# A change to a kernel

A Trainium2 kernel in Tile. Each change is traced through the code before it is run; then its result is given, and at the end why.

## The inputs

The reference program's inputs, by name, type and shape:

~~~text
x: float32 [128, 64, 128]
ctx_1024: float32 [128, 64, 128]
mask_1xS2_if1: int32 [1, 64]
L0_xattn_ln1_g: float32 [128]
L0_xattn_ln1_b: float32 [128]
L0_xattn_w_qkv: float32 [384, 128]
L0_xattn_w_prj1: float32 [128, 128]
L0_xattn_b_prj1: float32 [128]
L0_xattn_ln2_g: float32 [128]
L0_xattn_ln2_b: float32 [128]
L0_xattn_w_q: float32 [128, 128]
L0_xattn_w_kv: float32 [256, 128]
L0_xattn_w_prj2: float32 [128, 128]
L0_xattn_b_prj2: float32 [128]
L0_xattn_ln3_g: float32 [128]
L0_xattn_ln3_b: float32 [128]
L0_xattn_w_fc1: float32 [512, 128]
L0_xattn_b_fc1: float32 [512]
L0_xattn_w_fc2: float32 [128, 512]
L0_xattn_b_fc2: float32 [128]
L1_xattn_norm_w: float32 [128]
L1_xattn_Wq: float32 [128, 128]
L1_xattn_Wkv: float32 [256, 128]
L1_xattn_Wo: float32 [128, 128]
L2_xattn_Wqkv: float32 [128, 384]
L2_xattn_Wo1: float32 [128, 128]
L2_xattn_bo1: float32 [128]
L2_xattn_g1: float32 [128]
L2_xattn_b1: float32 [128]
L2_xattn_Wq: float32 [128, 128]
L2_xattn_Wk: float32 [128, 128]
L2_xattn_Wv: float32 [128, 128]
L2_xattn_Wo2: float32 [128, 128]
L2_xattn_bo2: float32 [128]
L2_xattn_g2: float32 [128]
L2_xattn_b2: float32 [128]
L2_xattn_W1: float32 [128, 512]
L2_xattn_bf1: float32 [512]
L2_xattn_W2: float32 [512, 128]
L2_xattn_bf2: float32 [128]
L2_xattn_g3: float32 [128]
L2_xattn_b3: float32 [128]
L3_xattn_Wqkv: float32 [128, 384]
L3_xattn_bqkv: float32 [384]
L3_xattn_Wos: float32 [128, 128]
L3_xattn_bos: float32 [128]
L3_xattn_Wq: float32 [128, 128]
L3_xattn_bq: float32 [128]
L3_xattn_Wkv: float32 [128, 256]
L3_xattn_bkv: float32 [256]
L3_xattn_Woc: float32 [128, 128]
L3_xattn_boc: float32 [128]
L3_xattn_W1: float32 [128, 512]
L3_xattn_b1: float32 [512]
L3_xattn_W2: float32 [512, 128]
L3_xattn_b2: float32 [128]
~~~

## The kernel

This version passes the check below.

~~~python
import heapq
from contextlib import ExitStack
import numpy as np
import concourse.bass as bass
import concourse.tile as tile
from concourse import mybir
from concourse._compat import with_exitstack
from concourse.masks import make_identity
F32 = mybir.dt.float32
BF16 = mybir.dt.bfloat16
I32 = mybir.dt.int32
AF = mybir.ActivationFunctionType
ALU = mybir.AluOpType
AX = mybir.AxisListType
P = 128
SEQ = 64
HEADS = 16
HD = 8
NT = 4
GT = NT * P
GB = GT // SEQ
NJ = HEADS // 2
HID = 512
NC4 = HID // P
SCALE = HD ** -0.5
NEG = 2.0 ** 100
VW = HD + 1
STEPS = 8
H_, M_, L_ = 0, 1, 2
PAIRS = [(H_, H_), (M_, H_), (H_, M_), (M_, M_), (L_, H_), (H_, L_)]
NSTACK = 16 * len(PAIRS)
R_PAD = NSTACK
R_MAX = NSTACK + 1
NROWS = NSTACK + 5
A_W = dict(wq=(0, 128), wk=(128, 128), wv=(256, 128), wo=(384, 128), wqr=(512, 128), wkr=(640, 128))
M_W = dict(fc1=(0, 512), fc2=(512, 512))
COLS = ["L0_ln1_g", "L0_ln1_b", "L0_ln2_g", "L0_ln2_b", "L0_ln3_g", "L0_ln3_b", "L1_norm_w",
        "L2_g1", "L2_b1", "L2_g2", "L2_b2", "L3_bq1", "L3_bk1", "L3_bv1", "L3_bq2", "L3_bk2", "L3_bv2",
        *[f"L{n}_bf1_{c}" for n in (0, 2, 3) for c in range(NC4)]]
ROWS = ["L0_bo1", "L0_bo2", "L0_bf2", "L2_bo1", "L2_g1", "L2_b1", "L2_bo2", "L2_g2", "L2_b2", "L2_bf2",
        "L2_g3", "L2_b3", "L3_bo1", "L3_bo2", "L3_bf2"]
K_HALF, K_COS, K_SIN, K_CAUSAL, K_CAUSAL_T, K_WIDTH = 0, 2, 66, 130, 194, 258
@with_exitstack
def kernel_body(ctx, tc, x, ctxT, mask, wa, wm, cols, rows, consts, out):
    nc = tc.nc
    ng = x.shape[0] // GT
    cp = ctx.enter_context(tc.tile_pool(name="const", bufs=1))
    p2 = ctx.enter_context(tc.tile_pool(name="p2", bufs=2))
    p3 = ctx.enter_context(tc.tile_pool(name="p3", bufs=3))
    pa = ctx.enter_context(tc.tile_pool(name="pa", bufs=5))
    ps_s = ctx.enter_context(tc.tile_pool(name="ps_s", bufs=2, space=bass.MemoryType.PSUM))
    ps_t = ctx.enter_context(tc.tile_pool(name="ps_t", bufs=2, space=bass.MemoryType.PSUM))
    ps_v = ctx.enter_context(tc.tile_pool(name="ps_v", bufs=2, space=bass.MemoryType.PSUM))
    ps_m = ctx.enter_context(tc.tile_pool(name="ps_m", bufs=2, space=bass.MemoryType.PSUM))
    x_dram = x.rearrange("(g t p) d -> g p t d", t=NT, p=P)
    out_dram = out.rearrange("(g t p) d -> g p t d", t=NT, p=P)
    xs = [cp.tile([P, NT, P], F32, tag=f"x{g}", name=f"x{g}") for g in range(ng)]
    col_sb = cp.tile([P, len(COLS)], F32, tag="cols", name="col_sb")
    row_sb = cp.tile([P, len(ROWS) * P], F32, tag="rows", name="row_sb")
    const_sb = cp.tile([P, K_WIDTH], F32, tag="consts", name="const_sb")
    mask_i = cp.tile([P, SEQ], I32, tag="mask_i", name="mask_i")
    maskT_i = cp.tile([P, 1], I32, tag="maskT_i", name="maskT_i")
    for g in range(3):
        nc.sync.dma_start(xs[g], x_dram[g])
    nc.scalar.dma_start(const_sb, consts)
    nc.scalar.dma_start(col_sb, cols)
    nc.scalar.dma_start(mask_i, mask.to_broadcast([P, SEQ]))
    for b in range(2):
        nc.scalar.dma_start(maskT_i[b * SEQ:(b + 1) * SEQ, :], mask.rearrange("o k -> k o"))
    nc.scalar.dma_start(row_sb, rows.to_broadcast([P, len(ROWS) * P]))
    def col(name):
        i = COLS.index(name)
        return col_sb[:, i:i + 1]
    def row(name):
        i = ROWS.index(name)
        return row_sb[:, i * P:(i + 1) * P].unsqueeze(1).to_broadcast([P, NT, P])
    ident = cp.tile([P, P], F32, tag="ident", name="ident")
    make_identity(nc, ident)
    identb = cp.tile([P, P], BF16, tag="identb", name="identb")
    nc.vector.tensor_copy(identb, ident)
    nhalf = cp.tile([P, NT], F32, tag="nhalf", name="nhalf")
    nc.gpsimd.memset(nhalf, -0.5)
    half_row = const_sb[:, K_HALF:K_HALF + 2]
    causal = const_sb[:, K_CAUSAL:K_CAUSAL + SEQ]
    causal_t = const_sb[:, K_CAUSAL_T:K_CAUSAL_T + SEQ]
    rope_cos = const_sb[:, K_COS:K_COS + SEQ].unsqueeze(1).to_broadcast([P, GB, SEQ])
    rope_sin = const_sb[:, K_SIN:K_SIN + SEQ].unsqueeze(1).to_broadcast([P, GB, SEQ])
    def masked(name, m):
        t = cp.tile([P, SEQ], BF16, tag=name, name=name)
        nc.vector.tensor_scalar(t, m, 1.0, NEG, ALU.subtract, ALU.mult)
        return t
    pad = cp.tile([P, SEQ], F32, tag="pad", name="pad")
    nc.vector.tensor_copy(pad, mask_i)
    pad_t = cp.tile([P, 1], F32, tag="pad_t", name="pad_t")
    nc.vector.tensor_copy(pad_t, maskT_i)
    self_m = cp.tile([P, SEQ], F32, tag="self_m", name="self_m")
    nc.vector.tensor_mul(self_m, causal, pad)
    self_mt = cp.tile([P, SEQ], F32, tag="self_mt", name="self_mt")
    nc.vector.tensor_scalar(self_mt, causal_t, pad_t[:, 0:1], None, ALU.mult)
    masks = dict(causal=(masked("causal_n", causal), masked("causal_nt", causal_t)),
                 self=(masked("self_n", self_m), masked("self_nt", self_mt)))
    pad_n = masked("pad_n", pad)
    qks = []
    for i in range(3):
        t = cp.tile([NROWS, NJ, 2, GT], BF16, tag=f"qk{i}", name=f"qk{i}")
        nc.vector.memset(t[R_PAD:NROWS], 0.0)
        qks.append(t)
    kbds = []
    ones = cp.tile([P, SEQ], BF16, tag="ones", name="ones")
    nc.vector.memset(ones, 1.0)
    n_kbd = 6
    for i in range(n_kbd):
        t = cp.tile([NROWS, NJ * 2, 2, SEQ], BF16, tag=f"kbd{i}", name=f"kbd{i}")
        for e in range(2):
            nc.vector.tensor_scalar(
                t[R_PAD:NROWS, :, e, :], ones[R_PAD:NROWS].unsqueeze(1).to_broadcast([5, NJ * 2, SEQ]),
                half_row[R_PAD:NROWS, e:e + 1], None, ALU.mult,
            )
            nc.vector.tensor_copy(
                t[R_PAD:R_MAX, :, e, :], pad_n[R_PAD:R_MAX].unsqueeze(1).to_broadcast([1, NJ * 2, SEQ])
            )
        kbds.append(t)
    pad_on = [False] * 3
    vbds = []
    for i in range(2):
        v = cp.tile([P, NT, 2, NJ, 2, VW], F32, tag=f"vbd{i}", name=f"vbd{i}")
        nc.gpsimd.memset(v, 0.0)
        flat = v.rearrange("p t b j e d -> p (t b j) e d")
        nc.gpsimd.memset(flat[0:SEQ, :, 0, HD:VW], 1.0)
        nc.gpsimd.memset(flat[SEQ:P, :, 1, HD:VW], 1.0)
        vbds.append(v)
    for g in range(3, ng):
        nc.scalar.dma_start(xs[g], x_dram[g])
    def normalized(xg, eps, rms=False):
        st = p2.tile([P, NT, 6], F32, tag="st", name="st")
        mv = p2.tile([P, NT, 2], F32, tag="mv", name="mv")
        rstd = p2.tile([P, NT], F32, tag="rstd", name="rstd")
        nmr = p2.tile([P, NT], F32, tag="nmr", name="nmr") if not rms else None
        xn = p2.tile([P, NT, P], F32, tag="xn", name="xn")
        for t in range(NT):
            nc.vector.bn_stats(st[:, t, :], xg[:, t, :])
        for t in range(NT):
            nc.vector.bn_aggr(mv[:, t, :], st[:, t, :])
        if rms:
            nc.gpsimd.tensor_tensor(rstd, mv[:, :, 0], mv[:, :, 0], ALU.mult)
            nc.gpsimd.tensor_tensor(rstd, rstd, mv[:, :, 1], ALU.add)
            nc.gpsimd.tensor_scalar(rstd, rstd, eps, None, ALU.add)
        else:
            nc.gpsimd.tensor_scalar(rstd, mv[:, :, 1], eps, None, ALU.add)
        nc.gpsimd.tensor_tensor(rstd, rstd, nhalf, ALU.pow)
        if not rms:
            nc.gpsimd.tensor_tensor(nmr, mv[:, :, 0], rstd, ALU.mult)
            nc.gpsimd.tensor_scalar(nmr, nmr, -1.0, None, ALU.mult)
        yield 2
        for t in range(NT):
            nc.scalar.activation(
                xn[:, t, :], xg[:, t, :], AF.Identity, scale=rstd[:, t:t + 1],
                bias=0.0 if rms else nmr[:, t:t + 1],
            )
        return xn
    def transposed(src, scale=None, bias=None, tag="hT"):
        pt = ps_m.tile([P, NT, P], F32, tag="m", name="pt")
        for t in range(NT):
            nc.tensor.transpose(pt[:, t, :], src[:, t, :], ident)
        yield 1
        hT = (p3 if tag == "hT" else p2).tile([P, GT], F32, tag=tag, name=tag)
        nc.scalar.activation(
            hT, pt.rearrange("p t d -> p (t d)"), AF.Identity, scale=1.0 if scale is None else scale,
            bias=0.0 if bias is None else bias,
        )
        return hT
    def affine(xg, xn, g, b):
        nc.gpsimd.tensor_tensor(xg, xn, row(g), ALU.mult)
        nc.gpsimd.tensor_tensor(xg, xg, row(b), ALU.add)
    def hidden(s, g):
        xg = xs[g]
        norm = s["norm"]
        if norm is None:
            yield 4
            return (yield from transposed(xg))
        if norm == "post_ln":
            xn = yield from normalized(xg, s["post_eps"])
            affine(xg, xn, s["g"], s["b"])
            yield 3
        else:
            yield 4
        xn = yield from normalized(xg, s["eps"], rms=norm == "rms")
        yield 1
        if norm == "post":
            affine(xg, xn, s["g"], s["b"])
        g, b = (col(s[k]) if k in s and norm != "post_ln" else None for k in "gb")
        return (yield from transposed(xn, g, b))
    def project(w, src):
        pm = ps_m.tile([P, GT], F32, tag="m", name="pm")
        nc.tensor.matmul(pm, w, src, start=True, stop=True)
        return pm
    def wt(s, name):
        start, width = (M_W if "act" in s else A_W)[name]
        return s["w"][:, start:start + width]
    def load_weights(s):
        i = s["slot"]
        if "act" in s:
            s["w"] = p2.tile([P, 2 * HID], F32, tag="wm", name="wm")
            nc.gpsimd.dma_start(s["w"], wm[i])
        else:
            s["w"] = p2.tile([P, 6 * P], F32, tag="wa", name="wa")
            n = (6 if s.get("rope") else 4) * P
            nc.gpsimd.dma_start(s["w"][:, :n], wa[i, :, :n])
    def pieces(s, st, which):
        src = st["hT"] if which == "q" else st["src"]
        w, base = wt(s, "w" + which), 0 if which == "q" else 3
        ph, pm, pl = (st["pc"][:, base + i, :] for i in range(3))
        a = project(w, src)
        yield 1
        if s.get("rope"):
            by_seq = lambda v: v.rearrange("p (b k) -> p b k", k=SEQ)
            t = p2.tile([P, GT], F32, tag="rope_t", name="rope_t")
            u = p2.tile([P, GT], F32, tag="rope_u", name="rope_u")
            nc.vector.tensor_tensor(by_seq(t), by_seq(a), rope_cos, ALU.mult)
            turned = project(wt(s, "w" + which + "r"), src)
            yield 1
            nc.vector.tensor_tensor(by_seq(u), by_seq(turned), rope_sin, ALU.mult)
            nc.gpsimd.tensor_tensor(t, t, u, ALU.add)
            yield 1
            nc.scalar.copy(ph, t)
            r = p2.tile([P, GT], F32, tag="r", name="r")
            nc.gpsimd.tensor_tensor(r, t, ph, ALU.subtract)
            yield 1
        else:
            b = col(s["b" + which]) if "b" + which in s else None
            r = p2.tile([P, GT], F32, tag="r", name="r")
            if b is None:
                nc.scalar.copy(ph, a)
                nc.vector.tensor_tensor(r, a, ph, ALU.subtract)
            else:
                nc.scalar.activation(ph, a, AF.Identity, bias=b)
                nc.vector.scalar_tensor_tensor(r, a, b, ph, ALU.add, ALU.subtract)
            yield 1
        nc.scalar.copy(pm, r)
        nc.gpsimd.tensor_tensor(pl, r, pm, ALU.subtract)
    def a_hidden(s, g, st):
        if g == 0:
            load_weights(s)
        if s["cross"]:
            c = p3.tile([P, GT], F32, tag="c", name="c")
            nc.sync.dma_start(c, ctxT[:, g * GT:(g + 1) * GT])
        st["hT"] = yield from hidden(s, g)
        st["src"] = c if s["cross"] else st["hT"]
        if "bo" in s:
            nc.gpsimd.tensor_tensor(xs[g], xs[g], row(s["bo"]), ALU.add)
    def a_queries(s, g, st):
        st["pc"] = p2.tile([P, 6, GT], BF16, tag="pc", name="pc")
        yield from pieces(s, st, "q")
    def a_keys(s, g, st):
        yield from pieces(s, st, "k")
    def a_stack(s, g, st):
        n = st["n"]
        qk = st["qk"] = qks[n % 3]
        on = s["mask"] == "cross"
        if on != pad_on[n % 3]:
            nc.vector.memset(qk[R_PAD:R_MAX, :, 0, :], 1.0 if on else 0.0)
            pad_on[n % 3] = on
        for c, (a, b) in enumerate(PAIRS):
            step = 3 + b - a
            nc.sync.dma_start(
                qk[16 * c:16 * c + 16].rearrange("p j e t -> p (j e t)"), st["pc"][:, a:a + step + 1:step, :]
            )
    def a_spread(s, g, st, t):
        n = st["n"]
        kb = kbds[(NT * n + t) % n_kbd]
        st["kb", t] = kb
        k = st["qk"][0:NSTACK, :, 1, t * P:(t + 1) * P].rearrange("p j (b k) -> p j b k", b=2)
        for e in range(2):
            nc.vector.tensor_scalar(
                kb[0:NSTACK, :, e, :].rearrange("p (j b) k -> p j b k", b=2), k, half_row[0:NSTACK, e:e + 1], None,
                ALU.mult,
            )
    def a_values(s, g, st):
        vb = st["vb"] = vbds[st["n"] % 2]
        pv = ps_m.tile([P, NT, NJ, 2, HD], F32, tag="m", name="pv")
        for t in range(NT):
            nc.tensor.matmul(
                pv[:, t].rearrange("p j e d -> p (j e d)"), st["src"][:, t * P:(t + 1) * P], wt(s, "wv"),
                start=True, stop=True,
            )
        yield 1
        for b in range(2):
            for e in range(2):
                nc.scalar.copy(
                    vb[e * SEQ:(e + 1) * SEQ, :, b, :, e, 0:HD], pv[b * SEQ:(b + 1) * SEQ, :, :, e, :]
                )
    def a_scores(s, g, st, i):
        t, jh = divmod(i, 2)
        sc = ps_s.tile([P, 4, 2, SEQ], F32, tag="s", name="sc")
        mask = s["mask"]
        dense = mask in masks
        if dense:
            nc.tensor.matmul(
                sc.rearrange("p j e k -> p (j e k)"), identb,
                masks[mask][0].unsqueeze(1).to_broadcast([P, 8, SEQ]), start=True, stop=False,
            )
        nr = R_MAX if mask == "cross" else NSTACK
        qk, kb = st["qk"], st["kb", t]
        for j4 in range(4):
            j = jh * 4 + j4
            for b in range(2):
                tok = t * P + b * SEQ
                nc.tensor.matmul(
                    sc[b * SEQ:(b + 1) * SEQ, j4].rearrange("p e k -> p (e k)"),
                    qk[0:nr, j, 0, tok:tok + SEQ],
                    kb[0:nr, 2 * j + b].rearrange("p e k -> p (e k)"),
                    start=not dense, stop=not dense or j4 == 3,
                )
        yield 1
        if t % 2 == 0 and jh == 0:
            st["mx"] = p2.tile([P, 2, 16], F32, tag="mx", name="mx")
        nc.vector.tensor_reduce(
            st["mx"][:, t % 2].rearrange("p (e j) -> p j e", e=2)[:, 4 * jh:4 * jh + 4], sc, AX.X, ALU.max
        )
    def a_maxima(s, g, st, tt):
        mx = st["mx"]
        nm = p2.tile([P, 2, 2, 16], BF16, tag="nm", name="nm")
        nc.vector.tensor_scalar(nm[:, :, 0], mx, -1.0, None, ALU.mult)
        nc.vector.scalar_tensor_tensor(nm[:, :, 1], mx, -1.0, nm[:, :, 0], ALU.mult, ALU.subtract)
        yield 1
        pt = ps_m.tile([P, 2, P], BF16, tag="m", name="nmt_ps")
        for t in range(2):
            nc.tensor.transpose(pt[0:32, t], nm[:, t].rearrange("p a m -> p (a m)"), identb)
        yield 1
        nmt = p2.tile([32, 2 * P], BF16, tag="nmt", name="nmt")
        nc.scalar.copy(nmt, pt[0:32].rearrange("p t q -> p (t q)"))
        nc.sync.dma_start(st["qk"][R_MAX:NROWS, :, 0, tt * 2 * P:(tt + 1) * 2 * P], nmt)
    def a_weights(s, g, st, i):
        t, jh = divmod(i, 2)
        sc = ps_t.tile([P, 8, SEQ], F32, tag="t", name="sct")
        mask = s["mask"]
        dense = mask in masks
        if dense:
            nc.tensor.matmul(
                sc.rearrange("p u q -> p (u q)"), identb,
                masks[mask][1].unsqueeze(1).to_broadcast([P, 8, SEQ]), start=True, stop=False,
            )
        qk, kb = st["qk"], st["kb", t]
        for u in range(8):
            j, b = jh * 4 + u // 2, u % 2
            tok = t * P + b * SEQ
            nc.tensor.matmul(
                sc[:, u], kb[0:NROWS, 2 * j + b].rearrange("p e k -> p (e k)"), qk[0:NROWS, j, 0, tok:tok + SEQ],
                start=not dense, stop=not dense or u == 7,
            )
        yield 1
        a = pa.tile([P, 8, SEQ], F32, tag="a", name="a")
        nc.scalar.activation(
            a.rearrange("p u q -> p (u q)"), sc.rearrange("p u q -> p (u q)"), AF.Exp, scale=SCALE
        )
        st["a", i] = a
    def a_average(s, g, st, i):
        t, jh = divmod(i, 2)
        a = st.pop(("a", i))
        if i % 4 == 0:
            st["av"] = ps_v.tile([P, 2, NJ, 2 * VW], F32, tag="v", name="av")
        av = st["av"]
        for u in range(8):
            j, b = jh * 4 + u // 2, u % 2
            nc.tensor.matmul(
                av[b * SEQ:(b + 1) * SEQ, t % 2, j], a[:, u], st["vb"][:, t, b, j].rearrange("p e d -> p (e d)"),
                start=True, stop=True,
            )
        if i % 4 == 3:
            yield 1
            if i == 3:
                st["o"] = p2.tile([P, NT, P], F32, tag="o", name="o")
            r = p2.tile([P, 2 * HEADS], F32, tag="rs", name="rs")
            v3 = av.rearrange("p t j (e d) -> p (t j e) d", d=VW)
            nc.vector.reciprocal(r, v3[:, :, HD])
            nc.vector.tensor_tensor(
                st["o"][:, t - 1:t + 1, :].rearrange("p u (h d) -> p (u h) d", d=HD), v3[:, :, 0:HD],
                r.unsqueeze(2).to_broadcast([P, 2 * HEADS, HD]), ALU.mult,
            )
    def a_turn(s, g, st):
        st["oT"] = yield from transposed(st["o"], bias=col(s["bv"]) if "bv" in s else None, tag="oT")
    def a_out(s, g, st):
        po = ps_m.tile([P, NT, P], F32, tag="m", name="po")
        for t in range(NT):
            nc.tensor.matmul(po[:, t, :], st["oT"][:, t * P:(t + 1) * P], wt(s, "wo"), start=True, stop=True)
        yield 1
        nc.vector.tensor_tensor(xs[g], po, xs[g], ALU.add)
    def m_hidden(s, g, st):
        if g == 0:
            load_weights(s)
        st["hT"] = yield from hidden(s, g)
        nc.gpsimd.tensor_tensor(xs[g], xs[g], row(s["bf2"]), ALU.add)
    def m_front(s, g, st, c):
        pm = ps_s.tile([P, GT], F32, tag="s", name="pm")
        nc.tensor.matmul(pm, wt(s, "fc1")[:, c * P:(c + 1) * P], st["hT"], start=True, stop=True)
        yield 1
        h = pa.tile([P, GT], F32, tag="a", name="h")
        nc.scalar.activation(h, pm, s["act"], bias=col(f"L{s['layer']}_bf1_{c}"))
        st["h", c] = h
    def m_back(s, g, st, c):
        if c == 0:
            st["po"] = ps_t.tile([P, NT, P], F32, tag="t", name="po")
        h = st.pop(("h", c))
        for t in range(NT):
            nc.tensor.matmul(
                st["po"][:, t, :], h[:, t * P:(t + 1) * P], wt(s, "fc2")[:, c * P:(c + 1) * P],
                start=c == 0 and t == 0, stop=c == NC4 - 1 and t == NT - 1,
            )
    def m_out(s, g, st):
        nc.vector.tensor_tensor(xs[g], st["po"], xs[g], ALU.add)
        if s["last"]:
            nc.sync.dma_start(out_dram[g], xs[g])
    stages = [
        dict(layer=0, cross=False, norm="ln", eps=1e-5, g="L0_ln1_g", b="L0_ln1_b", mask="causal", bo="L0_bo1"),
        dict(layer=0, cross=True, norm="ln", eps=1e-5, g="L0_ln2_g", b="L0_ln2_b", mask=None, bo="L0_bo2"),
        dict(layer=0, act=AF.Gelu, norm="ln", eps=1e-5, g="L0_ln3_g", b="L0_ln3_b", bf2="L0_bf2", last=False),
        dict(layer=1, cross=True, rope=True, norm="rms", eps=1e-6, g="L1_norm_w", mask=None),
        dict(layer=2, cross=False, norm=None, mask="self", bo="L2_bo1"),
        dict(layer=2, cross=True, norm="post", eps=1e-5, g="L2_g1", b="L2_b1", mask="cross", bo="L2_bo2"),
        dict(layer=2, act=AF.Gelu, norm="post", eps=1e-5, g="L2_g2", b="L2_b2", bf2="L2_bf2", last=False),
        dict(layer=3, cross=False, norm="post_ln", post_eps=1e-6, eps=1e-6, g="L2_g3", b="L2_b3", mask=None,
             bq="L3_bq1", bk="L3_bk1", bv="L3_bv1", bo="L3_bo1"),
        dict(layer=3, cross=True, norm="ln", eps=1e-6, mask=None, bq="L3_bq2", bk="L3_bk2", bv="L3_bv2", bo="L3_bo2"),
        dict(layer=3, act=AF.Gelu_apprx_tanh, norm="ln", eps=1e-6, bf2="L3_bf2", last=True),
    ]
    n_attn = n_mlp = 0
    for s in stages:
        if "act" in s:
            s["slot"], n_mlp = n_mlp, n_mlp + 1
        else:
            s["slot"], n_attn = n_attn, n_attn + 1
    attn_plan = [(-26, 9, a_hidden, None), (-16, 9, a_queries, None), (-14, 9, a_keys, None), (-7, 9, a_stack, None),
                 (4, 8, a_values, None), (20, 6, a_turn, None), (22, 6, a_out, None)]
    attn_plan += [(2 * t - 1, 7, a_spread, t) for t in range(NT)]
    attn_plan += [(i, 1, a_scores, i) for i in range(STEPS)]
    attn_plan += [(4 * t + 4, 5, a_maxima, t) for t in range(2)]
    attn_plan += [(9 + i, 2, a_weights, i) for i in range(STEPS)]
    attn_plan += [(11 + i, 3, a_average, i) for i in range(STEPS)]
    mlp_plan = [(-16, 9, m_hidden, None), (11, 6, m_out, None)]
    mlp_plan += [(2 * c, 1, m_front, c) for c in range(NC4)]
    mlp_plan += [(2 * c + 3, 3, m_back, c) for c in range(NC4)]
    events = []
    n = attn = 0
    for s in stages:
        for g in range(ng):
            st = dict(n=attn)
            attn += "act" not in s
            for step, order, part, arg in (mlp_plan if "act" in s else attn_plan):
                args = (s, g, st) if arg is None else (s, g, st, arg)
                heapq.heappush(events, (n * STEPS + step, order, len(events), part, args))
            n += 1
    count = len(events)
    while events:
        step, order, _, part, args = heapq.heappop(events)
        more = part(*args) if args is not None else part
        wait = next(more, None) if more is not None else None
        if wait is not None:
            count += 1
            heapq.heappush(events, (step + wait, order - 10, count, more, None))
ORDER = np.arange(P).reshape(NJ, 2, HD).transpose(1, 2, 0).reshape(-1)
def _tail(a):
    return a.reshape(NC4, P, -1).transpose(1, 0, 2).reshape(P, -1)
def _turned(w):
    return w.reshape(HEADS, 2, HD // 2, -1)[:, ::-1].reshape(P, -1)
def _constants():
    f = np.float32
    hd2 = HD // 2
    inv = (f(1.0) / f(10000.0) ** (np.arange(hd2, dtype=f) / f(hd2))).astype(f)
    ang = (np.arange(SEQ, dtype=f)[None, :] * inv[:, None]).astype(f)
    of = np.arange(P) % HD
    cos = np.cos(ang).astype(f)[of % hd2]
    sin = np.sin(ang).astype(f)[of % hd2] * np.where(of < hd2, f(-1), f(1))[:, None]
    tril = np.tril(np.ones((SEQ, SEQ), f))
    causal, causal_t = np.tile(tril, (2, 1)), np.tile(tril.T, (2, 1))
    row = np.arange(P)
    half_of = np.where(row < NSTACK, row // HD % 2, (row - R_MAX) % 2)
    half = ((half_of[:, None] == np.arange(2)[None, :]) & (row[:, None] != R_PAD)).astype(f)
    return np.ascontiguousarray(
        np.concatenate([half, cos[ORDER], sin[ORDER], causal, causal_t], axis=1).astype(f))
def _arrays(inputs):
    a = {k: np.asarray(v) for k, v in inputs.items()}
    L = [{k[len(f"L{n}_xattn_"):]: v for k, v in a.items() if k.startswith(f"L{n}_xattn_")} for n in range(4)]
    cat = lambda *parts: np.ascontiguousarray(np.concatenate(parts, axis=1))
    o = ORDER
    s0, s2, s3 = L[0]["w_qkv"].T, L[2]["Wqkv"], L[3]["Wqkv"]
    k0, k3 = L[0]["w_kv"].T, L[3]["Wkv"]
    wq, wk, wv = L[1]["Wq"], L[1]["Wkv"][:P], L[1]["Wkv"][P:]
    zero = np.zeros((P, 2 * P), np.float32)
    wa = np.stack([
        cat(s0[:, :P][:, o], s0[:, P:2 * P][:, o], s0[:, 2 * P:], L[0]["w_prj1"].T, zero),
        cat(L[0]["w_q"].T[:, o], k0[:, :P][:, o], k0[:, P:], L[0]["w_prj2"].T, zero),
        cat(wq.T[:, o], wk.T[:, o], wv.T, L[1]["Wo"].T, _turned(wq).T[:, o], _turned(wk).T[:, o]),
        cat(s2[:, :P][:, o], s2[:, P:2 * P][:, o], s2[:, 2 * P:], L[2]["Wo1"], zero),
        cat(L[2]["Wq"][:, o], L[2]["Wk"][:, o], L[2]["Wv"], L[2]["Wo2"], zero),
        cat(s3[:, :P][:, o], s3[:, P:2 * P][:, o], s3[:, 2 * P:], L[3]["Wos"], zero),
        cat(L[3]["Wq"][:, o], k3[:, :P][:, o], k3[:, P:], L[3]["Woc"], zero),
    ])
    wm = np.stack([cat(L[0]["w_fc1"].T, _tail(L[0]["w_fc2"].T)), cat(L[2]["W1"], _tail(L[2]["W2"])),
                   cat(L[3]["W1"], _tail(L[3]["W2"]))])
    v = {f"L0_{k}": L[0][k] for k in ("ln1_g", "ln1_b", "ln2_g", "ln2_b", "ln3_g", "ln3_b")}
    v["L0_bo1"], v["L0_bo2"], v["L0_bf2"] = L[0]["b_prj1"], L[0]["b_prj2"], L[0]["b_fc2"]
    v["L1_norm_w"] = L[1]["norm_w"]
    v |= {f"L2_{k}": L[2][k] for k in ("g1", "b1", "g2", "b2", "g3", "b3", "bo1", "bo2", "bf2")}
    v["L3_bq1"], v["L3_bk1"], v["L3_bv1"] = np.split(L[3]["bqkv"], 3)
    v["L3_bq2"] = L[3]["bq"]
    v["L3_bk2"], v["L3_bv2"] = np.split(L[3]["bkv"], 2)
    v["L3_bo1"], v["L3_bo2"], v["L3_bf2"] = L[3]["bos"], L[3]["boc"], L[3]["b2"]
    for k in ("L3_bq1", "L3_bk1", "L3_bq2", "L3_bk2"):
        v[k] = v[k][ORDER]
    for n, b in ((0, L[0]["b_fc1"]), (2, L[2]["bf1"]), (3, L[3]["b1"])):
        v |= {f"L{n}_bf1_{c}": b[c * P:(c + 1) * P] for c in range(NC4)}
    x = a["x"]
    return {
        "x": np.ascontiguousarray(x.reshape(-1, P)),
        "ctxT": np.ascontiguousarray(a["ctx_1024"].reshape(-1, P).T),
        "mask": np.ascontiguousarray(a["mask_1xS2_if1"]),
        "wa": wa, "wm": wm,
        "cols": np.ascontiguousarray(np.stack([v[k] for k in COLS], axis=1)),
        "rows": np.ascontiguousarray(np.concatenate([v[k] for k in ROWS])[None, :]),
        "consts": _constants(),
    }
def _program(arrays):
    import concourse.bacc as bacc
    nc = bacc.Bacc("TRN2", target_bir_lowering=False, num_devices=1)
    args = [
        nc.dram_tensor(f"in_{k}_dram", v.shape, mybir.dt.from_np(v.dtype), kind="ExternalInput").ap()
        for k, v in arrays.items()
    ]
    args.append(nc.dram_tensor("out_0_dram", arrays["x"].shape, F32, kind="ExternalOutput").ap())
    with tile.TileContext(nc, schedule_with_timeline_sim=True) as tc:
        kernel_body(tc, *args)
    return nc
def kernel(**inputs):
    from concourse.bass_utils import run_bass_kernel_spmd as run
    arrays = _arrays(inputs)
    nc = _program(arrays)
    r = run(nc, [{f"in_{k}_dram": v for k, v in arrays.items()}], core_ids=[0])
    return r.results[0]["out_0_dram"].reshape(inputs["x"].shape)
~~~

## The check

Each version is built for the chip and then run in the instruction-level simulator with its race detector on. The run must end, and the outputs must be finite and agree with the reference within bounds. A version can fail by a data race, a semaphore race, a deadlock, NaN or inf, wrong values, a read of memory that it has not written, or a refusal by the build. The simulator fills memory that was never written with NaN and refuses most reads of bytes that still belong to an earlier tile. Tile gives a tile its slot at its first write; tiles of one tag take their slots in the order in which the code first writes them, while other ready work may be reordered; a deadlock over slots is found when the kernel is built. The race detector takes semaphore waits and drains, with what follows from them, as order. Queue order serves between TensorE's matmuls and transposes, except in the row-tile case below; on another engine it does not order a compute instruction's write after an earlier compute instruction's read, whatever the distance. It also counts as data races, when nothing orders them, two engines on one PSUM bank and 32-partition quadrant, reads included; two matmuls from different row tiles of one tiling mode into one bank and quadrant; and two Pool instructions in which different Q7 cores both read or both write the same 16 partitions, the cores being counted from each operand's start partition. A wait on an engine's compute instruction covers its earlier compute instructions. Most reads of SBUF or PSUM bytes last written under another tensor's name are refused, padding included.

## Change 1, to the kernel above

~~~diff
--- before.py
+++ after.py
@@ -24,7 +24,7 @@
 NC4 = HID // P
 SCALE = HD ** -0.5
 NEG = 2.0 ** 100
-VW = HD + 1
+VW = 2 * HD + 2
 STEPS = 8
 H_, M_, L_ = 0, 1, 2
 PAIRS = [(H_, H_), (M_, H_), (H_, M_), (M_, M_), (L_, H_), (H_, L_)]
@@ -45,12 +45,13 @@
     nc = tc.nc
     ng = x.shape[0] // GT
     cp = ctx.enter_context(tc.tile_pool(name="const", bufs=1))
+    p1 = ctx.enter_context(tc.tile_pool(name="p1", bufs=1))
     p2 = ctx.enter_context(tc.tile_pool(name="p2", bufs=2))
     p3 = ctx.enter_context(tc.tile_pool(name="p3", bufs=3))
     pa = ctx.enter_context(tc.tile_pool(name="pa", bufs=5))
     ps_s = ctx.enter_context(tc.tile_pool(name="ps_s", bufs=2, space=bass.MemoryType.PSUM))
     ps_t = ctx.enter_context(tc.tile_pool(name="ps_t", bufs=2, space=bass.MemoryType.PSUM))
-    ps_v = ctx.enter_context(tc.tile_pool(name="ps_v", bufs=2, space=bass.MemoryType.PSUM))
+    ps_v = ctx.enter_context(tc.tile_pool(name="ps_v", bufs=1, space=bass.MemoryType.PSUM))
     ps_m = ctx.enter_context(tc.tile_pool(name="ps_m", bufs=2, space=bass.MemoryType.PSUM))
     x_dram = x.rearrange("(g t p) d -> g p t d", t=NT, p=P)
     out_dram = out.rearrange("(g t p) d -> g p t d", t=NT, p=P)
@@ -100,35 +101,43 @@
     masks = dict(causal=(masked("causal_n", causal), masked("causal_nt", causal_t)),
                  self=(masked("self_n", self_m), masked("self_nt", self_mt)))
     pad_n = masked("pad_n", pad)
-    qks = []
-    for i in range(3):
-        t = cp.tile([NROWS, NJ, 2, GT], BF16, tag=f"qk{i}", name=f"qk{i}")
-        nc.vector.memset(t[R_PAD:NROWS], 0.0)
-        qks.append(t)
-    kbds = []
     ones = cp.tile([P, SEQ], BF16, tag="ones", name="ones")
     nc.vector.memset(ones, 1.0)
-    n_kbd = 6
-    for i in range(n_kbd):
-        t = cp.tile([NROWS, NJ * 2, 2, SEQ], BF16, tag=f"kbd{i}", name=f"kbd{i}")
+    qss, kss = [], []
+    for i in range(3):
+        t = cp.tile([NROWS, NJ, GT], BF16, tag=f"qs{i}", name=f"qs{i}")
+        nc.vector.memset(t[R_PAD:NROWS], 0.0)
+        qss.append(t)
+        t = cp.tile([NROWS, NJ, GB, 2, SEQ], BF16, tag=f"ks{i}", name=f"ks{i}")
+        flat = t.rearrange("p j b e k -> p (j b) e k")
         for e in range(2):
             nc.vector.tensor_scalar(
-                t[R_PAD:NROWS, :, e, :], ones[R_PAD:NROWS].unsqueeze(1).to_broadcast([5, NJ * 2, SEQ]),
+                flat[R_PAD:NROWS, :, e, :], ones[R_PAD:NROWS].unsqueeze(1).to_broadcast([5, NJ * GB, SEQ]),
                 half_row[R_PAD:NROWS, e:e + 1], None, ALU.mult,
             )
             nc.vector.tensor_copy(
-                t[R_PAD:R_MAX, :, e, :], pad_n[R_PAD:R_MAX].unsqueeze(1).to_broadcast([1, NJ * 2, SEQ])
-            )
-        kbds.append(t)
+                flat[R_PAD:R_MAX, :, e, :], pad_n[R_PAD:R_MAX].unsqueeze(1).to_broadcast([1, NJ * GB, SEQ])
+            )
+        kss.append(t)
     pad_on = [False] * 3
+    spreads = []
+    for i in range(2):
+        t = cp.tile([P, 3, GB, 2, SEQ], BF16, tag=f"spread{i}", name=f"spread{i}")
+        nc.vector.memset(t, 0.0)
+        spreads.append(t)
     vbds = []
     for i in range(2):
-        v = cp.tile([P, NT, 2, NJ, 2, VW], F32, tag=f"vbd{i}", name=f"vbd{i}")
+        v = cp.tile([P, NT, 2, NJ, VW], F32, tag=f"vbd{i}", name=f"vbd{i}")
         nc.gpsimd.memset(v, 0.0)
-        flat = v.rearrange("p t b j e d -> p (t b j) e d")
-        nc.gpsimd.memset(flat[0:SEQ, :, 0, HD:VW], 1.0)
-        nc.gpsimd.memset(flat[SEQ:P, :, 1, HD:VW], 1.0)
+        flat = v.rearrange("p t b j d -> p (t b j) d")
+        for e in range(2):
+            nc.gpsimd.memset(flat[e * SEQ:(e + 1) * SEQ, :, 2 * HD + e:2 * HD + e + 1], 1.0)
         vbds.append(v)
+    avs = []
+    for i in range(2):
+        t = ps_v.tile([P, 2, 2 * P], F32, tag=f"av{i}", name=f"av{i}")
+        nc.vector.memset(t, 0.0)
+        avs.append(t)
     for g in range(3, ng):
         nc.scalar.dma_start(xs[g], x_dram[g])
     def normalized(xg, eps, rms=False):
@@ -200,7 +209,7 @@
     def load_weights(s):
         i = s["slot"]
         if "act" in s:
-            s["w"] = p2.tile([P, 2 * HID], F32, tag="wm", name="wm")
+            s["w"] = p1.tile([P, 2 * HID], F32, tag="wm", name="wm")
             nc.gpsimd.dma_start(s["w"], wm[i])
         else:
             s["w"] = p2.tile([P, 6 * P], F32, tag="wa", name="wa")
@@ -208,14 +217,19 @@
             nc.gpsimd.dma_start(s["w"][:, :n], wa[i, :, :n])
     def pieces(s, st, which):
         src = st["hT"] if which == "q" else st["src"]
-        w, base = wt(s, "w" + which), 0 if which == "q" else 3
-        ph, pm, pl = (st["pc"][:, base + i, :] for i in range(3))
+        w = wt(s, "w" + which)
+        if which == "q":
+            st["pq"] = p2.tile([P, 3, GT], BF16, tag="pq", name="pq")
+            ph, pm, pl = (st["pq"][:, i, :] for i in range(3))
+        else:
+            dense = p2.tile([P, 2, GT], BF16, tag="pk", name="pk")
+            ph, pm = (dense[:, i, :] for i in range(2))
         a = project(w, src)
         yield 1
         if s.get("rope"):
             by_seq = lambda v: v.rearrange("p (b k) -> p b k", k=SEQ)
-            t = p2.tile([P, GT], F32, tag="rope_t", name="rope_t")
-            u = p2.tile([P, GT], F32, tag="rope_u", name="rope_u")
+            t = p1.tile([P, GT], F32, tag="rope_t", name="rope_t")
+            u = p1.tile([P, GT], F32, tag="rope_u", name="rope_u")
             nc.vector.tensor_tensor(by_seq(t), by_seq(a), rope_cos, ALU.mult)
             turned = project(wt(s, "w" + which + "r"), src)
             yield 1
@@ -237,7 +251,19 @@
                 nc.vector.scalar_tensor_tensor(r, a, b, ph, ALU.add, ALU.subtract)
             yield 1
         nc.scalar.copy(pm, r)
-        nc.gpsimd.tensor_tensor(pl, r, pm, ALU.subtract)
+        if which == "q":
+            nc.gpsimd.tensor_tensor(pl, r, pm, ALU.subtract)
+            return
+        by_seq = lambda v: v.rearrange("p (b k) -> p b k", k=SEQ)
+        st["pk"] = spreads[st["n"] % 2]
+        for e in range(2):
+            own = slice(e * SEQ, (e + 1) * SEQ)
+            nc.vector.tensor_copy(st["pk"][own, H_, :, e, :], by_seq(ph[own]))
+        yield 1
+        for e in range(2):
+            own = slice(e * SEQ, (e + 1) * SEQ)
+            nc.vector.tensor_copy(st["pk"][own, M_, :, e, :], by_seq(pm[own]))
+            nc.gpsimd.tensor_tensor(st["pk"][own, L_, :, e, :], by_seq(r[own]), by_seq(pm[own]), ALU.subtract)
     def a_hidden(s, g, st):
         if g == 0:
             load_weights(s)
@@ -249,31 +275,24 @@
         if "bo" in s:
             nc.gpsimd.tensor_tensor(xs[g], xs[g], row(s["bo"]), ALU.add)
     def a_queries(s, g, st):
-        st["pc"] = p2.tile([P, 6, GT], BF16, tag="pc", name="pc")
         yield from pieces(s, st, "q")
     def a_keys(s, g, st):
         yield from pieces(s, st, "k")
-    def a_stack(s, g, st):
+    def a_stack_q(s, g, st):
         n = st["n"]
-        qk = st["qk"] = qks[n % 3]
+        q = st["qs"] = qss[n % 3]
         on = s["mask"] == "cross"
         if on != pad_on[n % 3]:
-            nc.vector.memset(qk[R_PAD:R_MAX, :, 0, :], 1.0 if on else 0.0)
+            nc.vector.memset(q[R_PAD:R_MAX], 1.0 if on else 0.0)
             pad_on[n % 3] = on
-        for c, (a, b) in enumerate(PAIRS):
-            step = 3 + b - a
+        for c, (i, _) in enumerate(PAIRS):
+            nc.sync.dma_start(q[16 * c:16 * c + 16].rearrange("p j t -> p (j t)"), st["pq"][:, i, :])
+    def a_stack_k(s, g, st):
+        k = st["ks"] = kss[st["n"] % 3]
+        for c, (_, i) in enumerate(PAIRS):
             nc.sync.dma_start(
-                qk[16 * c:16 * c + 16].rearrange("p j e t -> p (j e t)"), st["pc"][:, a:a + step + 1:step, :]
-            )
-    def a_spread(s, g, st, t):
-        n = st["n"]
-        kb = kbds[(NT * n + t) % n_kbd]
-        st["kb", t] = kb
-        k = st["qk"][0:NSTACK, :, 1, t * P:(t + 1) * P].rearrange("p j (b k) -> p j b k", b=2)
-        for e in range(2):
-            nc.vector.tensor_scalar(
-                kb[0:NSTACK, :, e, :].rearrange("p (j b) k -> p j b k", b=2), k, half_row[0:NSTACK, e:e + 1], None,
-                ALU.mult,
+                k[16 * c:16 * c + 16].rearrange("p j b e k -> p (j b e k)"),
+                st["pk"][:, i].rearrange("p b e k -> p (b e k)"),
             )
     def a_values(s, g, st):
         vb = st["vb"] = vbds[st["n"] % 2]
@@ -287,7 +306,7 @@
         for b in range(2):
             for e in range(2):
                 nc.scalar.copy(
-                    vb[e * SEQ:(e + 1) * SEQ, :, b, :, e, 0:HD], pv[b * SEQ:(b + 1) * SEQ, :, :, e, :]
+                    vb[e * SEQ:(e + 1) * SEQ, :, b, :, e * HD:(e + 1) * HD], pv[b * SEQ:(b + 1) * SEQ, :, :, e, :]
                 )
     def a_scores(s, g, st, i):
         t, jh = divmod(i, 2)
@@ -300,15 +319,14 @@
                 masks[mask][0].unsqueeze(1).to_broadcast([P, 8, SEQ]), start=True, stop=False,
             )
         nr = R_MAX if mask == "cross" else NSTACK
-        qk, kb = st["qk"], st["kb", t]
         for j4 in range(4):
             j = jh * 4 + j4
             for b in range(2):
                 tok = t * P + b * SEQ
                 nc.tensor.matmul(
                     sc[b * SEQ:(b + 1) * SEQ, j4].rearrange("p e k -> p (e k)"),
-                    qk[0:nr, j, 0, tok:tok + SEQ],
-                    kb[0:nr, 2 * j + b].rearrange("p e k -> p (e k)"),
+                    st["qs"][0:nr, j, tok:tok + SEQ],
+                    st["ks"][0:nr, j, 2 * t + b].rearrange("p e k -> p (e k)"),
                     start=not dense, stop=not dense or j4 == 3,
                 )
         yield 1
@@ -329,7 +347,7 @@
         yield 1
         nmt = p2.tile([32, 2 * P], BF16, tag="nmt", name="nmt")
         nc.scalar.copy(nmt, pt[0:32].rearrange("p t q -> p (t q)"))
-        nc.sync.dma_start(st["qk"][R_MAX:NROWS, :, 0, tt * 2 * P:(tt + 1) * 2 * P], nmt)
+        nc.sync.dma_start(st["qs"][R_MAX:NROWS, :, tt * 2 * P:(tt + 1) * 2 * P], nmt)
     def a_weights(s, g, st, i):
         t, jh = divmod(i, 2)
         sc = ps_t.tile([P, 8, SEQ], F32, tag="t", name="sct")
@@ -340,13 +358,13 @@
                 sc.rearrange("p u q -> p (u q)"), identb,
                 masks[mask][1].unsqueeze(1).to_broadcast([P, 8, SEQ]), start=True, stop=False,
             )
-        qk, kb = st["qk"], st["kb", t]
         for u in range(8):
-            j, b = jh * 4 + u // 2, u % 2
+            b, j = divmod(u, 4)
+            j += jh * 4
             tok = t * P + b * SEQ
             nc.tensor.matmul(
-                sc[:, u], kb[0:NROWS, 2 * j + b].rearrange("p e k -> p (e k)"), qk[0:NROWS, j, 0, tok:tok + SEQ],
-                start=not dense, stop=not dense or u == 7,
+                sc[:, u], st["ks"][0:NROWS, j, 2 * t + b].rearrange("p e k -> p (e k)"),
+                st["qs"][0:NROWS, j, tok:tok + SEQ], start=not dense, stop=not dense or u == 7,
             )
         yield 1
         a = pa.tile([P, 8, SEQ], F32, tag="a", name="a")
@@ -357,26 +375,37 @@
     def a_average(s, g, st, i):
         t, jh = divmod(i, 2)
         a = st.pop(("a", i))
-        if i % 4 == 0:
-            st["av"] = ps_v.tile([P, 2, NJ, 2 * VW], F32, tag="v", name="av")
-        av = st["av"]
+        av = avs[t // 2]
         for u in range(8):
-            j, b = jh * 4 + u // 2, u % 2
+            b, jj = divmod(u, 4)
+            q = (t % 2) * P + b * SEQ
             nc.tensor.matmul(
-                av[b * SEQ:(b + 1) * SEQ, t % 2, j], a[:, u], st["vb"][:, t, b, j].rearrange("p e d -> p (e d)"),
-                start=True, stop=True,
+                av[32 * jj:32 * jj + VW, jh, q:q + SEQ], st["vb"][:, t, b, jh * 4 + jj], a[:, u], start=True, stop=True
             )
         if i % 4 == 3:
             yield 1
-            if i == 3:
-                st["o"] = p2.tile([P, NT, P], F32, tag="o", name="o")
-            r = p2.tile([P, 2 * HEADS], F32, tag="rs", name="rs")
-            v3 = av.rearrange("p t j (e d) -> p (t j e) d", d=VW)
-            nc.vector.reciprocal(r, v3[:, :, HD])
-            nc.vector.tensor_tensor(
-                st["o"][:, t - 1:t + 1, :].rearrange("p u (h d) -> p (u h) d", d=HD), v3[:, :, 0:HD],
-                r.unsqueeze(2).to_broadcast([P, 2 * HEADS, HD]), ALU.mult,
-            )
+            ev = p2.tile([P, 2, 2 * P], F32, tag="ev", name="ev")
+            nc.scalar.copy(ev.rearrange("p h q -> p (h q)"), av.rearrange("p h q -> p (h q)"))
+            st["ev", t // 2] = ev
+    def a_divide(s, g, st, tt):
+        ev = st.pop(("ev", tt))
+        pt = ps_m.tile([P, 2, 2, 4, 32], F32, tag="m", name="av_ps")
+        for t in range(2):
+            for jh in range(2):
+                nc.tensor.transpose(
+                    pt[:, t, jh].rearrange("p j d -> p (j d)"), ev[:, jh, t * P:(t + 1) * P], ident
+                )
+        yield 1
+        if tt == 0:
+            st["o"] = p2.tile([P, NT, P], F32, tag="o", name="o")
+        r = p2.tile([P, 2 * NJ, 2], F32, tag="rs", name="rs")
+        pj = pt.rearrange("p t h j d -> p (t h j) d")
+        nc.vector.reciprocal(r, pj[:, :, 2 * HD:VW])
+        nc.vector.tensor_tensor(
+            st["o"][:, 2 * tt:2 * tt + 2].rearrange("p t (j e d) -> p (t j) e d", e=2, d=HD),
+            pj[:, :, 0:2 * HD].rearrange("p j (e d) -> p j e d", d=HD),
+            r.unsqueeze(3).to_broadcast([P, 2 * NJ, 2, HD]), ALU.mult,
+        )
     def a_turn(s, g, st):
         st["oT"] = yield from transposed(st["o"], bias=col(s["bv"]) if "bv" in s else None, tag="oT")
     def a_out(s, g, st):
@@ -429,13 +458,13 @@
             s["slot"], n_mlp = n_mlp, n_mlp + 1
         else:
             s["slot"], n_attn = n_attn, n_attn + 1
-    attn_plan = [(-26, 9, a_hidden, None), (-16, 9, a_queries, None), (-14, 9, a_keys, None), (-7, 9, a_stack, None),
-                 (4, 8, a_values, None), (20, 6, a_turn, None), (22, 6, a_out, None)]
-    attn_plan += [(2 * t - 1, 7, a_spread, t) for t in range(NT)]
+    attn_plan = [(-26, 9, a_hidden, None), (-16, 9, a_queries, None), (-14, 9, a_keys, None), (-8, 9, a_stack_q, None), (-8, 9, a_stack_k, None),
+                 (4, 8, a_values, None), (21, 6, a_turn, None), (23, 6, a_out, None)]
+    attn_plan += [(15 + 4 * t, 6, a_divide, t) for t in range(2)]
     attn_plan += [(i, 1, a_scores, i) for i in range(STEPS)]
     attn_plan += [(4 * t + 4, 5, a_maxima, t) for t in range(2)]
-    attn_plan += [(9 + i, 2, a_weights, i) for i in range(STEPS)]
-    attn_plan += [(11 + i, 3, a_average, i) for i in range(STEPS)]
+    attn_plan += [(8 + i, 2, a_weights, i) for i in range(STEPS)]
+    attn_plan += [(10 + i, 3, a_average, i) for i in range(STEPS)]
     mlp_plan = [(-16, 9, m_hidden, None), (11, 6, m_out, None)]
     mlp_plan += [(2 * c, 1, m_front, c) for c in range(NC4)]
     mlp_plan += [(2 * c + 3, 3, m_back, c) for c in range(NC4)]
~~~

### Trace

**1. Hunks in order.**
- `VW` goes from 9 to 18. A `p1` pool (bufs=1) is added, and `ps_v` drops to bufs=1.
- `qks`/`kbds` become `qss`/`kss` (3 each). `spreads` (2), a reshaped `vbds` and the PSUM tiles `avs` (2) are new.
- `wm`, `rope_t` and `rope_u` move to `p1`.
- `pieces` writes queries to `pq`. Keys go through a dense `pk` into a spread tile, by VectorE copies and Pool subtracts on half the partitions.
- `a_stack_q` and `a_stack_k` replace `a_stack` and `a_spread`.
- `a_scores` and `a_weights` index the new tiles, and the unit order is now b-major.
- `a_average` makes V stationary and evacuates to `ev`. `a_divide` transposes and divides.
- The plan shifts weights and averages one step earlier, and turn and out one later.

**2. PSUM space.** `av` is 2·256·4 = 2048 B, one bank. The banks are 2 (`s`) + 2 (`t`) + 2 (`av0`, `av1`) + 2 (`m`) = 8 of 8. `av_ps` is 2·2·4·32·4 = 2048 B, also one bank.

**3. SBUF space.**
- Old large constants: `qk` 3·16384 + `kbd` 6·4096 = 73728. New: `qs` 3·8192 + `ks` 3·16384 + `spread` 2·6144 = 86016, so +12288. `vbd` stays at 4608 each.
- p2 loses 2·(4096+2048+2048+6144) = 28672 and gains 2·(3072+2048+2048) = 14336. p1 adds 8192. The net change is +6144.
- The other constants are about 11.4 KB, `vbd` 9216, old p2 about 53376, p3 12288 and pa 10240. The old total is about 170344 + 2048·ng, the new one about 176488 + 2048·ng.
- `ng` is `x.shape[0] // GT`, that is 128·64 rows over 512, or 16. At 16 the new total is 209256 against about 212,800 (about 208 KiB), leaving about 3,500. Rounding the few tiny tiles to 32 B adds about 0.1 KB. At 8 there is ample room. It fits up to ng = 17.

**4. Is the key layout preserved?** `ORDER` puts a channel at partition p = e·64 + d·8 + j. The DMA maps source partition p to row p//8 = e·8 + d and j = p%8, and each source row of 8·2·64 = 1024 elements fills `b e k`. Partitions `own` of half e fill only slot e; the other slot keeps the zero of `nc.vector.memset(t, 0.0)`. The old code multiplied by `row // HD % 2`, which is the same e. `PAIRS` (a, b) still sends piece a of q and b of k to rows 16c..16c+15. Rows 96 to 100 of `ks` get the half pattern, then `pad_n` in row 96; rows 96 to 100 of `qs` get zeros. The product is unchanged.

**5. Do the Pool subtracts at start partition 64 race?** For e=1, `r[own]` is read by cores counted from partition 64, whereas full-width Pool instructions use cores 4 to 7 there. The Trainium skill's GPSIMD page says consecutive Pool instructions are no barrier between cores. Without rope, VectorE writes `r`. With rope, Pool writes `r`; then `nc.scalar.copy(pm, r)` waits on Pool, and the subtract waits on that copy for `pm`. For slot reuse under rope, the Pool write of the new `r` follows `nc.scalar.copy(ph, t)`, which waits on a Pool add later than the old subtract, and a wait on an engine's compute instruction covers its earlier compute instructions. Spread region L is always written with the same core mapping. The `vbd` column memsets overlap the whole-tile memset, a same-tile dependency that Tile tracks.

**6. Tile reuse.** `spreads[n%2]` is read by the DMAs at step −8 and rewritten from +4. `kss[n%3]` is last read by weights at 8+7 = 15, and the next stack comes at 24−8 = 16. `vbds[n%2]` is last used at 17, with the next copy at 21. The rope `t` of keys is first written at −13. The fourth part of queries, which reads its `t` last, is also at −13, but with order −21 against −1, so it is emitted first. One buffer is therefore enough. The three `wm` loads are whole stages apart.

**7. Order of emission.** Scores i=3 reduce at step 4 with order −9, before `a_maxima` with order 5. The `nmt` DMA goes at 6, before weights at 8. The second goes at 10, before weights i=4 at 12. Keys end at −11, or at −9 with rope; stacking is at −8. Weights i yield `a` at 9+i and averages use it at 10+i. `ev` is made at 14 and 18, divide runs at 15/16 and 19/20, turn at 21/22, out at 23/24. The next stage's first read of `xs[g]` is no earlier than 8·ng−22 after an attention stage. The earlier plan, ending at 23, needed ng ≥ 6, and then 26 > 24 still holds. The `post_ln` stage follows an MLP that ends at 11.

**8. Average matmul.** `lhsT` is `vb[:, t, b, j]` [128,18], `rhs` is `a[:, u]` [128,64], and the output is [18,64] at partitions 0, 32, 64 or 96. K is 128 throughout, so all use one row tile; the skill's TensorE page allows outputs starting at 0/32/64/96 as column tiles. Each matmul is a complete sum, so clearing other columns' written bits costs nothing. Both `a_weights` and `a_average` use `divmod(u, 4)`. For t=1, b=1: q = 192..255, the last quarter.

**9. Are partitions 18 to 31 of each quadrant unwritten?** The copy reads all 128 of them. `nc.vector.memset(t, 0.0)` wrote them under the same `av` name, and the PSUM page states that bits, not data, are cleared. The transpose therefore sees zeros.

**10. Divide.** `pt[:, t, jh]` has tokens on partitions and (j, 32) on columns. Columns 16+e hold the sum, from ones in rows of half e. `r` is [128,16,2]; the product is [128,16,2,8], and `(j e d)` gives head 2j+e as before. There is one PSUM tensor input per VectorE instruction.

**11. Could tag `m` lock up?** Modulo 8, step 5 now starts three tiles: hidden's transpose, `nmt_ps` and turn, on two slots. The third waits for the first's evacuation on ScalarE. That copy needs no PE instruction behind the third transpose, so no cycle forms. Tag `t` during an MLP: `po` holds one slot from 3 to 11, and attention's `sct` is drained at the next step before the next is written. `avs[0]` is evacuated at 14 and rewritten at 18.

**12. Weighing.** No step yields a fault. The riskiest accesses are the whole-bank read of `av`, closed by its memset, and the half-partition Pool subtract, which under rope the `pm` copy orders after the Pool write of `r`. Residual risk lies in SBUF room and in the shared `m` slots. The forecast is that it passes.

Verdict before the run: it passes the check (chance of passing: 77 in 100).

### Result

The version passed the check.

## Why change 1 passed

A near version was refused by the build:

~~~text
ValueError: Not enough space for pool "pa" with 10 kb per partition, max_allocated=0 in MemoryType.SB. There was 5.46875 kb per partition left
  Pool allocated at kernel.py:50
  line 564, in kernel: nc = _program(arrays)
  line 559, in _program: kernel_body(tc, *args)
~~~

From that version to this one:

~~~diff
--- before.py
+++ after.py
@@ -46,4 +46,5 @@
     ng = x.shape[0] // GT
     cp = ctx.enter_context(tc.tile_pool(name="const", bufs=1))
+    p1 = ctx.enter_context(tc.tile_pool(name="p1", bufs=1))
     p2 = ctx.enter_context(tc.tile_pool(name="p2", bufs=2))
     p3 = ctx.enter_context(tc.tile_pool(name="p3", bufs=3))
@@ -209,5 +210,5 @@
         i = s["slot"]
         if "act" in s:
-            s["w"] = p2.tile([P, 2 * HID], F32, tag="wm", name="wm")
+            s["w"] = p1.tile([P, 2 * HID], F32, tag="wm", name="wm")
             nc.gpsimd.dma_start(s["w"], wm[i])
         else:
@@ -228,6 +229,6 @@
         if s.get("rope"):
             by_seq = lambda v: v.rearrange("p (b k) -> p b k", k=SEQ)
-            t = p2.tile([P, GT], F32, tag="rope_t", name="rope_t")
-            u = p2.tile([P, GT], F32, tag="rope_u", name="rope_u")
+            t = p1.tile([P, GT], F32, tag="rope_t", name="rope_t")
+            u = p1.tile([P, GT], F32, tag="rope_u", name="rope_u")
             nc.vector.tensor_tensor(by_seq(t), by_seq(a), rope_cos, ALU.mult)
             turned = project(wt(s, "w" + which + "r"), src)
@@ -458,11 +459,11 @@
         else:
             s["slot"], n_attn = n_attn, n_attn + 1
-    attn_plan = [(-26, 9, a_hidden, None), (-16, 9, a_queries, None), (-14, 9, a_keys, None), (-11, 9, a_stack_q, None), (-7, 9, a_stack_k, None),
-                 (4, 8, a_values, None), (22, 6, a_turn, None), (24, 6, a_out, None)]
-    attn_plan += [(16 + 4 * t, 6, a_divide, t) for t in range(2)]
+    attn_plan = [(-26, 9, a_hidden, None), (-16, 9, a_queries, None), (-14, 9, a_keys, None), (-8, 9, a_stack_q, None), (-8, 9, a_stack_k, None),
+                 (4, 8, a_values, None), (21, 6, a_turn, None), (23, 6, a_out, None)]
+    attn_plan += [(15 + 4 * t, 6, a_divide, t) for t in range(2)]
     attn_plan += [(i, 1, a_scores, i) for i in range(STEPS)]
     attn_plan += [(4 * t + 4, 5, a_maxima, t) for t in range(2)]
-    attn_plan += [(9 + i, 2, a_weights, i) for i in range(STEPS)]
-    attn_plan += [(11 + i, 3, a_average, i) for i in range(STEPS)]
+    attn_plan += [(8 + i, 2, a_weights, i) for i in range(STEPS)]
+    attn_plan += [(10 + i, 3, a_average, i) for i in range(STEPS)]
     mlp_plan = [(-16, 9, m_hidden, None), (11, 6, m_out, None)]
     mlp_plan += [(2 * c, 1, m_front, c) for c in range(NC4)]
~~~

The easiest place to break is SBUF room. Change 1 adds 12288 B per partition of constants: `qs`, `ks` and `spread` take 86016 B where `qk` and `kbd` took 73728 B. The new pool `p1`, with `bufs=1`, pays for part of this. `wm` (4096 B), `rope_t` and `rope_u` (2048 B each) each exist once instead of twice, which saves 8192 B.

The near version kept all three in `p2`, and the message says pool "pa" needed 10 KiB with 5.46875 KiB left. Adding the saved 8 KiB gives 13.46875 KiB, so `pa` fits with 3.46875 KiB (3552 B) to spare. The rule, that a pool must fit in what the earlier pools leave, comes from the message. The near version's other plan steps play no part in that refusal.

One buffer stays correct. Under rope, queries last read `t` at step −13 in the event with order −21, and keys first write it at −13 with order −1, so the read is emitted first. The `wm` loads are stages apart.

Two other risks close in the code. `nc.vector.memset(t, 0.0)` on each `av` tile writes the rows that the 18-row matmuls skip, before the full-bank copy to `ev`. The half-partition Pool subtract's read of `r` follows `nc.scalar.copy(pm, r)`, which under rope waits for the Pool write of `r`.

The trace in hindsight. The forecast was right. Step 3 decided it, with step 6 showing that single buffers suffice. Step 3 found about 3,500 B left at 16, close to the 3552 B the message implies, while one group more or fewer moves 2048 B, so the message fits 16. The pass settles the doubts of step 12, SBUF room and the shared `m` slots. The `vbd` memsets in step 5 rested on Tile tracking the overlap, and the run reported no race there; chip behaviour is not run.

To carry over. When a rewrite enlarges constant tiles and pays for part of it by moving tags to a `bufs=1` pool, add up every pool in bytes against the limit, and check for each moved tag that its last read is emitted before its next first write.
